# A change to a kernel

A Trainium2 kernel in raw Bass. Each change is traced through the code before it is run; then its result is given, and at the end why.

## The inputs

From the reference program:

~~~python
kernel_name = 'mk_gnn_preln_d4_gnn_r32_9c6296'
~~~

The reference program's inputs, by name, type and shape:

~~~text
x: float32 [3125, 128]
src: int32 [50000]
dst: int32 [50000]
edge_attr_16: float32 [50000, 16]
edge_attr_4: float32 [50000, 4]
edge_attr_8: float32 [50000, 8]
node_type_4: int32 [3125]
L1_gnn_W1: float32 [160, 128]
L1_gnn_b1: float32 [128]
L1_gnn_W2: float32 [128, 128]
L1_gnn_b2: float32 [128]
L2_gnn_W_l: float32 [128, 128]
L2_gnn_b_l: float32 [128]
L2_gnn_W_r: float32 [128, 128]
L2_gnn_b_r: float32 [128]
L2_gnn_att: float32 [4, 32]
L2_gnn_bias: float32 [128]
L3_gnn_W_up_s: float32 [32, 32]
L3_gnn_W_up_v: float32 [32, 32]
L3_gnn_W_r1: float32 [8, 8]
L3_gnn_W_r2: float32 [8, 128]
L3_gnn_W_dn_s: float32 [64, 64]
L3_gnn_W_dn_v: float32 [64, 32]
L3_gnn_W_sk_s: float32 [4, 32, 64]
L3_gnn_W_sk_v: float32 [4, 32, 32]
~~~

## The kernel

This version passes the check below. Parts that the changes do not touch are left out, as marked.

~~~python
from contextlib import ExitStack
import concourse.bass as bass
from concourse import mybir
F32 = mybir.dt.float32
BF16 = mybir.dt.bfloat16
I32 = mybir.dt.int32
F32R = mybir.dt.float32r
ALU = mybir.AluOpType
ACT = mybir.ActivationFunctionType
AX = mybir.AxisListType.X
P = 128
NODES, D = 3125, 128
# ... lines 13 to 16 left out
NV = NT + NBLK - 1
VB = 5
NB = NV // VB
DEPTH = 3
# ... lines 21 to 25 left out
LAST = ((NB - 1) % DEPTH, (NB - 1) // DEPTH)
VG = -(-NV // P)
VW = VG * P
HEADS, C = 4, 32
# ... lines 30 to 40 left out
MSG = 256
# ... lines 42 to 64 left out
SA = 17
# ... lines 66 to 77 left out
assert NB * VB == NV and (NB - PEEL) % DEPTH == 0 and AV <= BANKS - 1 and AB * AV < GA * P and SLOTS % 2 == 0 and NVA == NT + SUBS - 1 and SPAN * P <= 4096 and SUBS % PER_BLK == 0 and OBLK == 2 and OVER < P
def gnn_program(nc, x, edge_ids, last_dst, edge_attrs, species, w1a, w1b, b1, w2, row_params, wlr, wup,
                wr1, wr2, wdn_a, wdn_b, wsk, out):
    ctx = ExitStack()
    with ctx:
# ... lines 83 to 86 left out
        def dram(name, shape, dt=F32):
            return nc.dram_tensor(name, shape, dt).ap()
# ... lines 89 to 97 left out
        X = sb("X", [P, NBLK, D])
# ... lines 99 to 112 left out
        SCR = place("SCR", [P, 7688])
# ... lines 114 to 118 left out
        G = place("G", [P, DEPTH, VB, D])
        OH = place("OH", [P, DEPTH, VB, P])
# ... lines 121 to 128 left out
        block_words = sb("block_words", [1, NB], I32)
# ... lines 130 to 159 left out
        PS = ctx.enter_context(nc.psum_tensor("PS", [P, 8, 512], F32))
        PSF = PS[:, :, :].rearrange("p a b -> p (a b)")
        def view(t, offset, dims, parts=P, dt=None):
            t, at = t if isinstance(t, tuple) else (t, 0)
            width = 1
            for n in t.shape[1:]:
                width *= n
            return bass.AP(t, offset + at, [[width, parts]] + [list(d) for d in dims])
# ... lines 168 to 187 left out
        def exact(at, dims, parts=P):
            tensor, offset = at
            name = [n for n, u in (("HB", HB), ("RX", RX), ("SCR", SCR), ("AT", AT), ("EI", EI), ("G", G), ("begins", begins)) if u is tensor][0]
# ... lines 191 to 198 left out
        KS = view(OH, 0, [[NVA + 1, 2], [1, NVA + 1]])
# ... lines 200 to 227 left out
        for i in range(LAYERS):
            nodes = list(range(NBLK)) if i % 2 else list(range(NBLK - 1, -1, -1))
            for b in list(range(NBLK, SBLK)) + nodes:
                n = len(STEPS)
                fetch, last = 0, -1
                if n < FIRST:
                    STEPS.append((i, b, None, 0, -1))
# ... lines 235 to 241 left out
                STEPS.append((i, b, slot, fetch, last))
# ... lines 243 to 246 left out
        BATCH_OF = [list(range(NB * (n - FIRST) // SPREAD, NB * (n + 1 - FIRST) // SPREAD)) if FIRST <= n < FULL else [] for n in range(N_STEP)]
        assert sum(BATCH_OF, []) == list(range(NB))
# ... lines 249 to 251 left out
        ACC = view(RX, 0, [[MSG, NBLK], [1, MSG]])
# ... lines 253 to 287 left out
        hot_fetches = lambda i: len(range(i, NB, FETCH_RING)) if i < FETCH_RING else 0
# ... lines 289 to 324 left out
        LASTM_AT = LAST_AT + P
        KEEP_AT = LASTM_AT + HEADS * len(GROUPS)
        DIF_AT, ARG_AT, FACTOR_AT = KEEP_AT + 8, KEEP_AT + 12, KEEP_AT + 16
        CARRY_AT = 7200
        assert FACTOR_AT + HEADS <= CARRY_AT and CARRY_AT + 2 * P <= SH * (NV + 1)
        PRE_AT, SUF_AT, SIDE_AT, STATIC_AT = 512, 1024, 1536, 1792
        ROW_W = NV + 1
        assert STATIC_AT + 3 * ROW_W <= NBLK * HW
        SCAN_AT = RADIAL_AT + RG * P
        assert SCAN_AT + 4 * ROW_W <= 7688
        DENS, Z_PS = NPAD, 7 * 512
        assert DENS + 8 * NBLK <= Z_PS
        STARTS = [g * P + p0 for g, p0, _ in GROUPS]
        SIZE = [min(SB, NV - SB * j) for j in range(NS)]
        GROUP_OF = [max(i for i in range(len(GROUPS)) if STARTS[i] <= SB * j) for j in range(NS)]
        FIRST_SUM = [GROUP_OF.index(i) for i in range(len(GROUPS))]
        RATED = [-(-(g * P + p1) // SB) for g, p0, p1 in GROUPS]
        assert all(v % SB == 0 for v in STARTS)
        SUM_STEPS = []
        for j, i in enumerate(GROUP_OF):
            k = RATED[i] + 6
            if j:
                here = SUM_STEPS[-1]
                full = SUM_STEPS.count(here) >= (3 if here >= NS else 2 if here % 4 == 3 else 1)
                k = max(k, here + (1 if full or GROUP_OF[j - 1] != i else 0))
            SUM_STEPS.append(k)
        N_STEPS = SUM_STEPS[-1] + 2
        assert all(SUM_STEPS[FIRST_SUM[i]] < RATED[i + 1] + 5 for i in range(len(GROUPS) - 1))
        sums_at = lambda k: [j for j in range(NS) if SUM_STEPS[j] == k]
        group_at = lambda k, d: [i for i in range(len(GROUPS)) if RATED[i] + 1 + d == k]
        def rows_of(t, first, n, offset, dims):
            t, at = t if isinstance(t, tuple) else (t, 0)
            width = 1
            for m in t.shape[1:]:
                width *= m
            return bass.AP(t, first * width + offset + at, [[width, n]] + [list(d) for d in dims])
        def back_rows(j):
            return AT, RB_AT + j % BACK * SB * D
        PAD = 96
        assert 2 * SB * PAD <= NBLK * 32 and DENS + 8 * (NBLK - 1) + PAD <= Z_PS
        def padded(j):
            return means, j % 2 * SB * PAD
        def OHS(j):
            return view(AT, SPECIES_AT + NPAD + SPECIES * OUTW + j % DEPTH * SB * P, [[P, SB], [1, P]])
        self_exp = view(SCR, 0, [[1, 2 * HEADS * NBLK]])
        static = lambda i, at, n, step=1: view(HB, STATIC_AT + i * ROW_W + at, [[step, n]], 4)
        scan = lambda i, at, n, step=1: view(SCR, SCAN_AT + i * ROW_W + at, [[step, n]], 4)
        carry = lambda i, at, n: view(AT, CARRY_AT + i * P + at, [[1, n]], 4)
        M_AT = 0
        C_AT = DEPTH * VB * MSG
        T_AT = C_AT + VB * C
        U_AT = T_AT + 3 * VB * C
        CH_AT = U_AT + VB * C
        W_AT = CH_AT + DEPTH * P
        AC_AT = NBLK * OUTW
        SKIP_AT = SPECIES_AT + NPAD
        HM_AT = SKIP_AT + SPECIES * OUTW
        assert HM_AT + 2 * SPECIES * 2 * P <= SH * (NV + 1)
        SKIP_STEP = 3
        assert SKIP_STEP * (NBLK + 1) < NB - DEPTH
        KEPT = 20
# ... lines 386 to 391 stand in the diff
        def s(name):
            if name not in S:
                S[name] = sem(name)
            return S[name]
        block = ctx.enter_context(nc.Block())
        def batches(eng, body):
            for k in range(NB):
                body(k, k % DEPTH, k // DEPTH)
        uses = lambda p: (NB - 1 - p) // DEPTH + 1
        def before(p, m):
            return (p - 1, m) if p else (DEPTH - 1, m - 1)
        def late(k, n):
            return not (isinstance(k, int) and k < n)
        def written(n):
            return 16 * CHUNKS * n
        def load_all(eng):
            for t, a in ((w1a_s, w1a), (w1b_s, w1b), (b1_s, b1), (w2_s, w2), (wlr_s, wlr), (wup_s, wup),
                         (wr2_s, wr2), (wdna_s, wdn_a), (wdnb_s, wdn_b)):
                eng.dma_start(t[:], a).then_inc(s("weights_loaded"), 16)
            eng.dma_start(rows_s[:], row_params.partition_broadcast(P)).then_inc(s("weights_loaded"), 16)
        W_ALL = 10 * 16
        HALVES = ((0, 13), (13, NBLK))
        END_PARTS = ((0, 8), (8, 15), (15, 20), (20, NBLK))
        turn_bank = lambda n, g: g if n else (0, 1, 7)[g % 3]
        passes = ["score", "conv"]
        @block.sync
        def _(sp):
            sp.dma_start(rowi[:, 0:NT], last_dst).then_inc(s("last_loaded"), 16)
            sp.wait_ge(s("constants_made"), 1)
            sp.dma_start(X[:, 0:NBLK - 1, :], x[0:(NBLK - 1) * P, :].rearrange("(b p) d -> p b d", p=P)).then_inc(s("x_loaded"), 16)
            sp.dma_start(X[0:NODES - (NBLK - 1) * P, NBLK - 1, :], x[(NBLK - 1) * P:NODES, :]).then_inc(s("x_loaded"), 16)
            sp.wait_ge(s("blocks_turned"), 1)
            sp.dma_start(block_of_visit, vrow[:, 0:P]).then_inc(s("blocks_out"), 16)
            sp.wait_ge(s("blocks_out"), 16)
            sp.dma_start(rowi[:, 2 * NT:2 * NT + VW], block_of_visit.rearrange("g v -> (g v)").rearrange("(o n) -> o n", o=1)).then_inc(s("blocks_in"), 16)
            def store_radial_rows(g):
                sp.wait_ge(s(f"attrs_in{g % 2}"), 16 * (g // 2 + 1))
                sp.dma_start(radial_rows[g * P:(g + 1) * P, :], view(SCR, (g % 2) * N_ATTR * P + 20 * P, [[1, 8 * P]])).then_inc(s(f"radial_rows_stored{g % 2}"), 16)
            for g in range(2):
                store_radial_rows(g)
            sp.wait_ge(s("kinds_ready"), 1)
            for g in range(VG):
                sp.dma_start(dst_in_block[g * P * P:(g + 1) * P * P].rearrange("(p n) -> p n", p=P),
                             view(RX, 20 * P + g * P // 2, [[1, P // 2]]).bitcast(mybir.dt.int16)).then_inc(s("near_stored"), 16)
            for g in range(2, VG):
                store_radial_rows(g)
            sp.wait_ge(s("fill_copied_act"), N_FILL)
            sp.dma_start(vector_rows, view(AT, (SH + 1) * (NV + 1), [[1, 3 * (NV + 1)]])).then_inc(s("vectors_moved"), 16)
            sp.wait_ge(s("stores_planned"), 1)
            for b in range(SBLK):
                copied = sp.value_load(store_words[0:1, b:b + 1], min_val=PER_BLK // 2, max_val=SLOTS // 2) if b < NBLK else SLOTS // 2
                sp.wait_ge(s("pair_copied"), copied)
                at = b % RING * P if b < NBLK else (RING + b - NBLK) * P
                m = ROWS_OF[b]
                sp.dma_start(adjacency[b][:, 0:NBLK * m].rearrange("p (c n) -> p c n", c=NBLK), wide(at, m).bitcast(F32)).then_inc(s(f"block_moved{b % RING}"), 16)
            for r in range(RING):
                sp.wait_ge(s(f"block_moved{r}"), 16 * stored(r))
            sp.wait_ge(s("vectors_moved"), 16)
            for n, (i, b, slot, fetch, last) in enumerate(STEPS):
                if n == 2 * SBLK + RING + 1:
                    sp.wait_ge(s("block_updated"), 2 * NBLK)
# ... lines 453 to 464 left out
            sp.wait_ge(s("attrs_summed"), NB)
            sp.dma_start(view(AT, SPECIES_AT + NPAD + SPECIES * OUTW, [[1, VW]], 1).bitcast(I32),
                         block_of_visit.rearrange("g v -> (g v)").rearrange("(o n) -> o n", o=1)).then_inc(s("blocks_in"), 16)
            for i in range(2):
# ... lines 469 to 473 left out
                if i == 0:
                    sp.wait_ge(s("attrs_summed"), NB)
# ... lines 476 to 503 left out
                if i == 1:
                    def load_hidden(k, p, m):
                        if late(k, DEPTH):
# ... lines 507 to 510 left out
            for piece_no, (b0, b1) in enumerate(END_PARTS):
# ... lines 512 to 518 left out
        def _(pool):
# ... lines 520 to 559 left out
            for k in range(NB):
# ... lines 561 to 576 left out
            for i, name in ((1, "conv"),):
                pool.wait_ge(s("table_written"), written(i + 1))
                def gather(k, p, m):
                    if late(k, DEPTH):
# ... lines 581 to 587 left out
        def _(act):
# ... lines 589 to 685 left out
                        copy_means(g)
                for g in range(GRP):
                    if n == FULL + 4 + (g + 1) // 3:
                        copy_picked(g)
            norm_part(1)
            act.wait_ge(s("weights_loaded"), W_ALL)
            for g in range(7):
                w = min(4, NBLK - 4 * g) * P
                act.wait_ge(s("hidden_made"), g + 1)
                act.activation(hid[:, g * 512:g * 512 + w], PS[:, 2 + g % 5, 0:w], ACT.Identity, bias=b1_s[:, 0:1]).then_inc(s("hidden_biased"), 1)
            norm_part(2)
            def sum_one_hot(j):
                v, n = SB * j, SIZE[j]
                if j >= DEPTH:
                    act.wait_ge(s("sum_done"), j - DEPTH + 1)
                hot = OHS(j)
                for q in range(n):
                    ins = act.activation(hot[:, q], iota[:], ACT.Abs, bias=view(EI, 3 * VW + v + q, [[1, 1]]), scale=-1.0)
                ins.then_inc(s("sum_distance"), 1)
                i = GROUP_OF[j]
                act.wait_ge(s("probs_ready"), i + 1)
                act.wait_ge(s("maxima_placed"), 2 * i + 1)
                if j >= 2:
                    act.wait_ge(s("sum_done"), j - 1)
                act.copy(view(*padded(j), [[PAD, n], [HEADS, 2], [1, HEADS]]), view(HT, v * HEADS, [[HEADS, n], [MS_AT, 2], [1, HEADS]]))
                act.wait_ge(s("sum_distance"), j + 1)
                hot = hot.rearrange("p a b -> p (a b)")[:, 0:n * P]
                act.activation(hot, hot, ACT.Relu, bias=1.0, scale=-1.0).then_inc(s("sum_hot"), 1)
            act.wait_ge(s("sum_words_made"), 1)
            for k in range(N_STEPS):
                if 1 <= k <= RG // 2:
                    act.wait_ge(s("hidden_pre_made"), k)
                    act.activation(view(SCR, RADIAL_AT + (k - 1) * 256, [[1, 256]]), PS[:, 5, 0:256], ACT.Silu,
                                   scale=8.0 ** -0.5).then_inc(s("radial_hidden_ready"), 1)
                for i in group_at(k, 4):
                    if i:
                        act.wait_ge(s("maxima_placed"), 2 * i)
                        act.activation(view(AT, FACTOR_AT, [[1, HEADS]]), view(AT, ARG_AT, [[1, HEADS]]), ACT.Exp).then_inc(s("factor_ready"), 1)
                for j in sums_at(k):
                    sum_one_hot(j)
                for i in group_at(k, 3):
                    g, p0, p1 = GROUPS[i]
                    probs = view(HT, STARTS[i] * HEADS, [[1, (p1 - p0) * HEADS]])
                    act.wait_ge(s("below_max"), 2 * i + 2)
                    act.activation(probs, probs, ACT.Exp).then_inc(s("probs_ready"), 1)
            act.wait_ge(s("self_below_max"), 1)
            act.activation(self_exp, self_exp, ACT.Exp).then_inc(s("self_prob_ready"), 1)
            for half, (b0, b1) in enumerate(HALVES):
                act.wait_ge(s("elu_arg"), half + 1)
                act.activation(XR[:, b0:b1, :], H[:, b0:b1, :], ACT.Relu, scale=-1.0).then_inc(s("elu_exp"), 1)
                act.wait_ge(s("elu_exp"), 2 * half + 1)
                act.activation(XR[:, b0:b1, :], XR[:, b0:b1, :], ACT.Exp, scale=-1.0).then_inc(s("elu_exp"), 1)
            norm_part(3)
            for g in range(1, 7, 2):
                act.wait_ge(s("up_made"), g + 1)
                act.activation(view(RX, XL_AT + g * 512, [[1, 4 * P]]), PS[:, g, :], ACT.Copy, scale=32.0 ** -0.5).then_inc(s("up_copied_act"), 1)
            def conv(k, p, m):
                if late(k, 1):
                    weights_and_hot(k - 1, before(p, m)[0])
            def weights_and_hot(k, p):
# ... lines 746 to 752 stand in the diff
                b = k // SKIP_STEP - 1
                if k % SKIP_STEP == 1 and 0 <= b < NBLK:
                    act.wait_ge(s("skip_made"), b + 1)
                    act.activation(skip_sum(b), PS[:, 7, 0:OUTW], ACT.Copy, scale=0.5 * 32.0 ** -0.5).then_inc(s("skip_copied"), 1)
                act.wait_ge(s("conv_distance"), k + 1)
                oh = OH[:, p].rearrange("p a b -> p (a b)")
                act.activation(oh, oh, ACT.Relu, bias=1.0, scale=-1.0).then_inc(s("conv_hot"), 1)
            batches(act, conv)
            weights_and_hot(NB - 1, LAST[0])
            def gate_part(piece_no):
                b0, b1 = END_PARTS[piece_no]
                gates = view(SCR, b0 * OUTW, [[OUTW, b1 - b0], [1, 64]])
                act.wait_ge(s("update_ready"), piece_no + 1)
                act.activation(gates, gates, ACT.Silu).then_inc(s("gates_ready"), 1)
            for b in range(NBLK):
                act.wait_ge(s("acc_turned"), b + 1)
                if b >= 4:
                    act.wait_ge(s("update_made"), b - 3)
                act.activation(view(SCR, AC_AT + (b % 4) * 256, [[1, 256]]), PS[:, b % 4, 0:256], ACT.Copy, scale=SUM_SCALE).then_inc(s("final_copied"), 1)
                for piece_no, (b0, b1) in enumerate(END_PARTS[:-1]):
                    if b == b1 + 2:
                        gate_part(piece_no)
            gate_part(len(END_PARTS) - 1)
        @block.vector
        def _(dve):
            steps = [0]
            def done(ins):
                steps[0] += 1
                ins.then_inc(s("dve_step"), 1)
                dve.wait_ge(s("dve_step"), steps[0])
            def mark(ins):
                steps[0] += 1
                ins.then_inc(s("dve_step"), 1)
                return steps[0]
            def node_stats(n, b):
                if n == 1:
                    return view(self_score, 6 * b, [[1, 6]]) if b < 16 else view(node_max, 6 * (b - 16), [[1, 6]])
                return view(RX, XL_AT + 6 * b, [[1, 6]])
            def norm(n):
                to = H0[:, :, 0:D] if n == 0 else H
                mean_var = view(RX, XL_AT + 6 * NBLK, [[2, NBLK], [1, 2]])
                if n != 1:
                    for b in range(NBLK):
                        ins = dve.bn_stats(node_stats(n, b), X[:, b, :])
                    done(ins)
                for b in range(NBLK):
                    ins = dve.bn_aggr(mean_var[:, b], node_stats(n, b))
                done(ins)
                dve.tensor_scalar(small[:, 3, :], mean_var[:, :, 1], LN_EPS, None, ALU.add).then_inc(s("var_ready"), 1)
                dve.wait_ge(s("std_ready"), n + 1)
                done(dve.reciprocal(small[:, 5, :], small[:, 4, :]))
                dve.scalar_tensor_tensor(small[:, 2, :], mean_var[:, :, 0], -1.0, small[:, 5, :], ALU.mult, ALU.mult).then_inc(s("norm_scales"), 1)
                for b in range(4 * ACT_GROUPS, NBLK):
                    ins = dve.tensor_scalar(to[:, b, :], X[:, b, :], mean_var[:, b, 0:1], small[:, 5, b:b + 1], ALU.subtract, ALU.mult)
                done(ins)
                rest = to[:, 4 * ACT_GROUPS:NBLK, :]
                dve.tensor_scalar(rest, rest, 0.0, None, ALU.max).then_inc(s("normed_dve"), 1)
            def turned_h(n):
                for g in range(7):
                    w = min(4, NBLK - 4 * g) * P
# ... lines 813 to 918 left out
            done(dve.tensor_copy(block_words[:], view(begins, B0, [[VB, NB]], 1).bitcast(I32)))
            for q in range(1, VB):
                done(dve.tensor_scalar(rowi[:, 0:NB], view(begins, B0 + q, [[VB, NB]], 1).bitcast(I32), 5 * q, None, ALU.logical_shift_left))
                done(dve.tensor_tensor(block_words[:], block_words[:], rowi[:, 0:NB], ALU.bitwise_or))
# ... lines 923 to 950 left out
            dve.tensor_copy(view(EI, 2 * VW + 3, [[VB, NB]]).bitcast(I32), view(EI, 2 * VW + 3, [[VB, NB]]))
# ... lines 952 to 991 left out
            def attr_batch(k):
# ... lines 993 to 999 left out
                half = lambda at: view(G, at, [[SA, VB], [1, SA]])
# ... lines 1001 to 1006 left out
                split = mark(dve.tensor_scalar(half(HIGH_AT).bitcast(I32), attrs(SA).bitcast(I32), 12, 12, ALU.logical_shift_right,
# ... lines 1008 to 1010 left out
                split = mark(dve.tensor_tensor(half(LOW_AT), attrs(SA), half(HIGH_AT), ALU.subtract))
# ... lines 1012 to 1038 left out
            def update_node(n):
# ... lines 1040 to 1056 left out
                added = dve.scalar_tensor_tensor(X[:, b, :], scratch, 1.0 / (1.0 + i), X[:, b, :], ALU.mult, ALU.add)
                if i < LAYERS - 1:
                    added = mark(added)
                    dve.wait_ge(s("dve_step"), split)
                    dve.tensor_tensor(exact(low(1 - p, b), [[1, D]]), scratch, part(high(1 - p, b)), ALU.subtract).then_inc(s("block_updated"), 1)
                    dve.wait_ge(s("dve_step"), added)
                else:
                    added.then_inc(s("block_updated"), 1)
# ... lines 1065 to 1067 left out
            def attr_means():
                dve.wait_ge(s("attrs_summed"), NB)
# ... lines 1070 to 1135 left out
            def hot_by_dst(k):
# ... lines 1137 to 1140 left out
                dve.tensor_scalar(view(OH, k % DEPTH * VB * P, [[1, w]]), near(k % DEPTH)[:, 0:w], tv[:, 0, 0:1], None, ALU.is_equal).then_inc(s("z_hot"), 1)
# ... lines 1142 to 1149 left out
            def rate(k):
# ... lines 1151 to 1163 left out
                for d, piece in enumerate((scan_visits, carry_over, take_carries, below_maxima, place_maxima)):
                    for i in group_at(k, d):
                        piece(i)
                if k < NS:
                    dve.wait_ge(s("z_read"), k + 1)
                    rows = z(k, [[1, n * D]])
                    leaky.append(mark(dve.scalar_tensor_tensor(rows, rows, 0.2, rows, ALU.mult, ALU.max)))
# ... lines 1171 to 1283 left out
            def rescale(i):
# ... lines 1285 to 1291 left out
                acc = PSF[:, bass.ds(at, D)].rearrange("p (h c) -> p h c", h=HEADS)
                dve.tensor_tensor(acc, acc, view(AT, FACTOR_AT, [[1, HEADS], [0, C]]), ALU.mult)
# ... lines 1294 to 1315 left out
                    begin(k)
                if k == RG // 2 + 1:
                    dve.wait_ge(s("radial_hidden_ready"), RG // 2)
                    dve.memset(PS[:, 5, :], 0.0).then_inc(s("sums_zeroed"), 1)
                for j in sums_at(k):
                    if j in FIRST_SUM[1:]:
                        rescale(GROUP_OF[j])
                    weigh(j)
            sums8 = view(PS, DENS, [[8, NBLK], [1, 8]])
            old, own = (view(SCR, j * HEADS * NBLK, [[HEADS, NBLK], [1, HEADS]]) for j in range(2))
            done(dve.tensor_tensor(old, self_score[:], view(no_edges, 0, [[1, NBLK], [0, HEADS]]), ALU.mult))
            dve.wait_ge(s("sum_done"), NS)
            done(dve.tensor_tensor(old, old, sums8[:, :, 4:8], ALU.add))
            done(dve.tensor_tensor(node_max[:], self_score[:], old, ALU.max))
            dve.tensor_tensor(own, self_score[:], node_max[:], ALU.subtract)
            dve.tensor_tensor(old, old, node_max[:], ALU.subtract).then_inc(s("self_below_max"), 1)
            dve.wait_ge(s("self_prob_ready"), 1)
            done(dve.tensor_tensor(node_max[:], old, sums8[:, :, 0:4], ALU.mult))
            done(dve.tensor_tensor(node_max[:], node_max[:], own, ALU.add))
            done(dve.tensor_scalar(node_max[:], node_max[:], 1e-16, None, ALU.add))
            done(dve.reciprocal(node_max[:], node_max[:]))
            dve.tensor_tensor(self_prob[:], own, node_max[:], ALU.mult)
            done(dve.tensor_tensor(node_max[:], old, node_max[:], ALU.mult))
            for half, (b0, b1) in enumerate(HALVES):
                n = b1 - b0
                heads = lambda t: t[:, b0:b1, :].rearrange("p b (h c) -> p b h c", h=HEADS)
                factor = lambda t: view(t, b0 * HEADS, [[HEADS, n], [1, HEADS], [0, C]])
                h_half, x_half = H[:, b0:b1, :], X[:, b0:b1, :]
                weighted = view(RX, b0 * D, [[D, n], [1, D]])
                dve.tensor_tensor(heads(H), heads(XL), factor(self_prob), ALU.mult)
                done(dve.tensor_tensor(heads(XR), view(PS, b0 * D, [[D, n], [C, HEADS], [1, C]]), factor(node_max), ALU.mult))
                dve.tensor_tensor(h_half, h_half, weighted, ALU.add).then_inc(s("elu_arg"), 1)
                dve.wait_ge(s("elu_arg"), half + 1)
                done(dve.scalar_tensor_tensor(x_half, h_half, 0.0, x_half, ALU.max, ALU.add))
            for half, (b0, b1) in enumerate(HALVES):
                dve.wait_ge(s("elu_exp"), 2 * half + 2)
                ins = dve.scalar_tensor_tensor(X[:, b0:b1, :], XR[:, b0:b1, :], -1.0, X[:, b0:b1, :], ALU.add, ALU.add)
            done(ins)
            norm(3)
            turned_h(2)
            for g in range(7):
                w = min(4, NBLK - 4 * g) * P
                if g % 2 == 0:
                    dve.wait_ge(s("up_made"), g + 1)
                    dve.tensor_scalar(view(RX, XL_AT + g * 512, [[1, w]]), PS[:, g, 0:w], 32.0 ** -0.5, None, ALU.mult).then_inc(s("up_copied"), 1)
                if (4 * g + w // P) // CB > 4 * g // CB:
                    dve.wait_ge(s("up_copied"), g // 2 + 1)
                    dve.wait_ge(s("up_copied_act"), (g + 1) // 2)
                    dve.memset(small[:, 6, g:g + 1], 0.0).then_inc(s("table_ready"), 1)
            def by_species(g):
                w = min(2, NBLK - 2 * g) * P
                for kind in range(SPECIES):
                    ins = dve.scalar_tensor_tensor(view(AT, HM_AT + (g % 2 * SPECIES + kind) * 2 * P, [[1, w]]),
                                                   view(AT, SPECIES_AT + g * 2 * P, [[1, w]]), float(kind),
                                                   view(HT, g * 2 * P, [[1, w]]), ALU.is_equal, ALU.mult)
                ins.then_inc(s("by_species"), 1)
            dve.wait_ge(s("species_ready"), 1)
            by_species(0)
            by_species(1)
            dve.wait_ge(s("table_written"), written(2))
            done(dve.memset(view(RX, 0, [[1, NBLK * MSG]]), 0.0))
# ... lines 1377 to 1400 stand in the diff
                dve.wait_ge(s("conv_weights"), k + 1)
                dve.tensor_tensor(view(SCR, T_AT, [[96, VB], [C, 3], [1, C]]), view(G, g0 + C, [[D, VB], [C, 3], [1, C]]),
# ... lines 1403 to 1431 stand in the diff
                dve.wait_ge(s("update_made"), b + 1)
                dve.scalar_tensor_tensor(view(SCR, b * OUTW, [[1, OUTW]]), PS[:, 4 + b % 4, 0:OUTW], 0.5 * 32.0 ** -0.5, skip_sum(b), ALU.mult, ALU.add).then_inc(s("update_copied"), 1)
                if b + 1 in [b1 for b0, b1 in END_PARTS]:
                    dve.wait_ge(s("update_copied"), b + 1)
                    dve.memset(small[:, 7, :], 0.0).then_inc(s("update_ready"), 1)
                for piece_no, (b0, b1) in enumerate(END_PARTS):
                    if b != min(b1 + 2, NBLK - 1):
                        continue
                    at = lambda c, dims: view(SCR, b0 * OUTW + c, [[OUTW, b1 - b0]] + dims)
                    dve.wait_ge(s("gates_ready"), piece_no + 1)
                    for i3 in range(3):
                        ins = dve.tensor_tensor(at(64 + 32 * i3, [[1, 32]]), at(64 + 32 * i3, [[1, 32]]), at(32, [[1, 32]]), ALU.mult)
                    done(ins)
                    dve.tensor_tensor(X[:, b0:b1, 0:32], X[:, b0:b1, 0:32], at(0, [[1, 32]]), ALU.add)
                    xv = view(X, b0 * D + 32, [[D, b1 - b0], [3, 32], [1, 3]])
                    dve.tensor_tensor(xv, xv, at(64, [[1, 32], [32, 3]]), ALU.add).then_inc(s("result_ready"), 1)
        @block.tensor
        def _(pe):
            def turn_h(n):
                for b in range(NBLK):
                    if b % 4 == 0:
                        if n == 0 and b >= 12:
                            pe.wait_ge(s("ht_ready"), b // 4 - 2)
                        if b < 4 * ACT_GROUPS:
                            pe.wait_ge(s("normed_act"), ACT_GROUPS * (n + 1) + b // 4 + 1)
                        elif b == 4 * ACT_GROUPS:
                            pe.wait_ge(s("normed_dve"), n + 2)
                    ins = pe.transpose(PS[:, turn_bank(n, b // 4), (b % 4) * P:(b % 4 + 1) * P], H[:, b, :], ident[:])
                    if b % 4 == 3 or b == NBLK - 1:
                        ins.then_inc(s("h_turned"), 1)
            pe.wait_ge(s("constants_made"), 8)
            pe.wait_ge(s("merge_ready"), 1)
            pe.matmul(PS[:, 2, 0:NT], ones_row[:], last_of_tile, start=True, stop=True)
            pe.matmul(PS[:, 3, 0:NT], ones_row[:], sub_of_tile, start=True, stop=True).then_inc(s("merge_spread"), 1)
            pe.wait_ge(s("ends_ready"), 1)
            pe.matmul(PS[:, 0, 0:NT], ones_row[:], rowf[:, 0:NT], start=True, stop=True).then_inc(s("ends_spread"), 1)
            pe.wait_ge(s("merge_found"), 1)
            pe.wait_ge(s("constants_made"), 12)
            for g in range(GA):
                row = PS[0:1, 3, g * P:(g + 1) * P] if g < 4 else PS[0:1, 1, 3 * P:4 * P]
                pe.matmul(row, stv[:, 4, g:g + 1], ident[:], start=True, stop=True)
            for g in range(2):
                ins = pe.matmul(PS[0:1, 1, (g + 1) * P:(g + 2) * P], stv[:, 2, g:g + 1], ident[:], start=True, stop=True)
                ins = pe.matmul(PS[0:1, 2, g * P:(g + 1) * P], stv[:, 6, g:g + 1], ident[:], start=True, stop=True)
            ins.then_inc(s("merge_turned"), 1)
            pe.wait_ge(s("blocks_ready"), 1)
            pe.transpose(PS[0:4, 1, 0:P], tv[:, 4, :], ident[:]).then_inc(s("blocks_in_psum"), 1)
            pe.wait_ge(s("blocks_turned"), 1)
            def turn_fills(first, last):
                for f in range(first, last):
                    g, j = FILLS[f]
                    if j == 2:
                        pe.wait_ge(s(f"attrs_in{g % 2}"), 16 * (g // 2 + 1))
                    if f == KINDS_AT:
                        pe.wait_ge(s("kinds_ready"), 1)
                        pe.wait_ge(s("keys_copied"), GA)
                    if nth(f) >= 4:
                        last = max(i for i in range(f) if fill_bank(i) == fill_bank(f))
                        pe.wait_ge(s("fill_copied_act"), last + 1)
                    n = 4 if j != 1 else 1
# ... lines 1492 to 1508 left out
            for k in range(AB):
                _, words = nc.values_load_multi_w_load_instructions(bank_words[0:1, k * BANK_W:(k + 1) * BANK_W], engines=[mybir.EngineType.PE], min_val=0, max_val=(BANKS - 1) * 512,
                                                                    skip_runtime_bounds_check_because="a masked and shifted bank number, or the count of a slot")
# ... lines 1512 to 1548 left out
            for n, (i, b, slot, fetch, last) in enumerate(STEPS):
# ... lines 1550 to 1557 left out
                for j, c in enumerate(order):
                    if i and n % SBLK == 0 and j in (0, NBLK - 2):
                        pe.wait_ge(s("block_updated"), NBLK * i - (2 if j == 0 else 0))
                    ins = pe.matmul(PS[0:m, n % 2, 0:2 * w], (adj(slot) if slot is not None else first_adj(b))(c, m), both(i % 2, c, w), start=j == 0, stop=j == NBLK - 1 and not node)
# ... lines 1562 to 1624 left out
            def turned(k):
# ... lines 1626 to 1632 left out
                for q in range(SIZE[k]):
                    b = (word >> (5 * q)) & 31
                    ins = pe.matmul(view(PS, Z_PS + q * P, [[1, P]]), view(OH, (k % DEPTH * VB + q) * P, [[1, P]]),
# ... lines 1636 to 1679 left out
                ins.then_inc(s("turned_out"), 1)
            def turn_maxima(i, k):
                g, p0, p1 = GROUPS[i]
                n = min(P, NV - g * P)
                pe.wait_ge(s("to_turn"), 3 * i + 3)
                pe.wait_ge(s("z_read"), min(k + 1, NS))
                for h in range(HEADS):
                    ins = pe.transpose(view(PS, Z_PS + h * P, [[1, n]]), view(HB, PRE_AT + h * P, [[1, P]], n), ident[0:n, 0:n])
                ins.then_inc(s("turned_out"), 1)
            def spread_shift(i, k):
                if i == 0:
                    return
                pe.wait_ge(s("below_max"), 2 * i + 1)
                pe.wait_ge(s("z_read"), min(k + 1, NS))
                pe.matmul(view(PS, Z_PS + 8, [[1, HEADS]]), view(AT, LAST_AT, [[1, P]]), view(AT, LASTM_AT + (i - 1) * HEADS, [[1, HEADS]]), start=True, stop=True)
                pe.matmul(view(PS, Z_PS + 12, [[1, HEADS]]), ones_row[:], view(HT, MS_AT + STARTS[i] * HEADS, [[1, HEADS]], 1),
                          start=True, stop=True).then_inc(s("shift_made"), 1)
            pe.wait_ge(s("xl_copied"), 7)
            pe.wait_ge(s("xr_copied"), 7)
            pe.wait_ge(s("sum_words_made"), 1)
            turned(0)
            spread_ends()
            for k in range(N_STEPS + 1):
                for d, turn in enumerate((turn_scores, turn_ends, turn_carries, turn_maxima, spread_shift)):
                    for i in group_at(k, d):
                        turn(i, k)
                if k + 1 < NS:
                    turned(k + 1)
                for j in sums_at(k - 1):
                    weighted_sums(j)
            turn_h(2)
            for b in range(NBLK):
                if b % 4 == 0:
                    pe.wait_ge(s("ht_ready"), 14 + b // 4 + 1)
                ins = pe.matmul(PS[:, b // 4, (b % 4) * P:(b % 4 + 1) * P], HTF[:, b * P:(b + 1) * P], wup_s[:], start=True, stop=True)
                if b % 4 == 3 or b == NBLK - 1:
                    ins.then_inc(s("up_made"), 1)
            pe.wait_ge(s("up_copied"), 4)
            pe.wait_ge(s("up_copied_act"), 3)
            def conv(k, p, m):
                pe.wait_ge(s(f"hidden_back{p}"), 16 * (m + 1))
                if late(k, 1):
                    pe.wait_ge(s("conv_weights"), k)
                for q, n in ((0, 4), (4, 1)):
                    ins = pe.matmul(view(PS, 5 * 512 + q * P, [[1, n * P]]), view(SCR, CH_AT + p * P, [[1, P]], 8 * VB),
                                    view(wr2_s, q * P, [[1, n * P]], 8 * VB), start=True, stop=True)
                ins.then_inc(s("conv_weights_made"), 1)
                if late(k, 2):
                    sums(k - 2, before(*before(p, m))[0])
                b = k // SKIP_STEP - 1
                if k % SKIP_STEP == 0 and 0 <= b < NBLK:
                    skip(b)
            def skip(b):
                if b:
                    pe.wait_ge(s("skip_copied"), b)
                pe.wait_ge(s("by_species"), b // 2 + 1)
                for kind in range(SPECIES):
                    ins = pe.matmul(PS[:, 7, 0:OUTW], view(AT, HM_AT + (b // 2 % 2 * SPECIES + kind) * 2 * P + b % 2 * P, [[1, P]]),
                                    view(AT, SKIP_AT + kind * OUTW, [[1, OUTW]]), start=kind == 0, stop=kind == SPECIES - 1)
                ins.then_inc(s("skip_made"), 1)
# ... lines 1740 to 1750 stand in the diff
            def update(b):
                if b >= 4:
                    pe.wait_ge(s("update_copied"), b - 3)
                ps = PS[:, 4 + b % 4, :]
                pe.wait_ge(s("final_copied"), b + 1)
                sums_t = lambda j: view(SCR, AC_AT + (b % 4) * 256 + j * P, [[1, P]])
                pe.matmul(ps[:, 0:96], sums_t(0), wdna_s[:], start=True, stop=False, skip_group_check=True)
                ins = pe.matmul(ps[:, 96:160], sums_t(1), wdnb_s[:], start=True, stop=True, skip_group_check=True)
                ins.then_inc(s("update_made"), 1)
            pe.wait_ge(s("messages_summed"), 1)
            for b in range(NBLK):
                if b >= 4:
                    pe.wait_ge(s("final_copied"), b - 3)
                for j in range(2):
                    ins = pe.transpose(PS[:, b % 4, j * P:(j + 1) * P], view(RX, b * MSG + j * P, [[1, P]]), ident[:])
                ins.then_inc(s("acc_turned"), 1)
                if b >= 2:
                    update(b - 2)
            update(NBLK - 2)
            update(NBLK - 1)
def kernel(x, src, dst, edge_attr_16, edge_attr_4, edge_attr_8, node_type_4, L1_gnn_W1, L1_gnn_b1, L1_gnn_W2, L1_gnn_b2,
           L2_gnn_W_l, L2_gnn_b_l, L2_gnn_W_r, L2_gnn_b_r, L2_gnn_att, L2_gnn_bias, L3_gnn_W_up_s, L3_gnn_W_up_v,
           L3_gnn_W_r1, L3_gnn_W_r2, L3_gnn_W_dn_s, L3_gnn_W_dn_v, L3_gnn_W_sk_s, L3_gnn_W_sk_v):
    import numpy as np
    import concourse.bacc as bacc
    from concourse.bass_utils import run_bass_kernel_spmd
    a = lambda t: np.ascontiguousarray(np.asarray(t))
    f32, i32 = np.float32, np.int32
    ids = np.full((3, NT * P), NPAD - 1, i32)
    ids[0, :EDGES], ids[1, :EDGES] = a(src), a(dst)
    ids[2, 1:], ids[2, 0] = ids[1, :-1], -1
    attrs = np.zeros((NT * P, N_ATTR), f32)
    attrs[:EDGES] = np.concatenate([a(edge_attr_16), a(edge_attr_4), a(edge_attr_8)], 1)
    types = np.zeros((NPAD,), i32)
    types[:NODES] = a(node_type_4)
    up = np.zeros((D, D), f32)
    up[0:32, 0:32] = a(L3_gnn_W_up_s)
    for i in range(3):
        up[32 + i::3, 32 + 32 * i:64 + 32 * i] = a(L3_gnn_W_up_v)
    skip = np.zeros((D, SPECIES, OUTW), f32)
    skip[0:32, :, 0:64] = a(L3_gnn_W_sk_s).transpose(1, 0, 2)
    for i in range(3):
        skip[32 + i::3, :, 64 + 32 * i:96 + 32 * i] = a(L3_gnn_W_sk_v).transpose(1, 0, 2)
    wr1 = np.zeros((8, VB, VB, 8), f32)
    wr2 = np.zeros((VB, 8, VB, P), f32)
    for q in range(VB):
        wr1[:, q, q, :] = a(L3_gnn_W_r1)
        wr2[q, :, q, :] = a(L3_gnn_W_r2)
    dn_a, dn_b = np.zeros((P, 96), f32), np.zeros((P, 64), f32)
    dn_a[0:64, 0:64] = a(L3_gnn_W_dn_s)
    dn_a[64:128, 64:96] = dn_b[0:64, 0:32] = dn_b[64:128, 32:64] = a(L3_gnn_W_dn_v)
    arrays = {
        "x": a(x),
        "edge_ids": a(ids.reshape(3, NT, P).transpose(1, 0, 2).reshape(NT, 3 * P)),
        "last_dst": a(ids[1, P - 1::P].reshape(1, NT)),
        "edge_attrs": a(attrs.reshape(NT, P, N_ATTR).transpose(0, 2, 1).reshape(NT, N_ATTR * P)),
        "species": types,
        "w1a": a(L1_gnn_W1)[0:D], "w1b": a(a(L1_gnn_W1)[D:D + 32]), "b1": a(L1_gnn_b1).reshape(D, 1), "w2": a(L1_gnn_W2),
        "row_params": np.concatenate([a(L1_gnn_b2), a(L2_gnn_att).reshape(-1), a(L2_gnn_bias), a(L2_gnn_b_l), a(L2_gnn_b_r)]),
        "wlr": a(np.concatenate([a(L2_gnn_W_l).T, a(L2_gnn_W_r).T], 1)),
# ... lines 1811 to 1814 left out
    handles = [nc.dram_tensor(f"in_{n}", v.shape, mybir.dt.from_np(v.dtype), kind="ExternalInput").ap() for n, v in arrays.items()]
    handles.append(nc.dram_tensor("out", (NODES, D), F32, kind="ExternalOutput").ap())
# ... lines 1817 to 1819 left out
~~~

## The check

Each version is built for the chip and then run in the instruction-level simulator with its race detector on. The run must end, and the outputs must be finite and agree with the reference within bounds. A version can fail by a data race, a semaphore race, a deadlock, NaN or inf, wrong values, a read of memory that it has not written, or a refusal by the build. The simulator fills memory that was never written with NaN and refuses most reads of bytes that still belong to an earlier tile.

## Change 1, to the kernel above

~~~diff
--- before.py
+++ after.py
@@ -386,6 +386,8 @@
         def skip_sum(b):
             return view(AT, (SH + 4) * (NV + 1) + b * OUTW, [[1, OUTW]]) if b < KEPT else view(HB, (b - KEPT) * OUTW, [[1, OUTW]])
         assert KEPT * OUTW <= (ROWS - SH - 4) * (NV + 1)
+        def message_bank(k, q):
+            return PS[:, q, k % 2 * MSG:(k % 2 + 1) * MSG]
         def bc(ap_tensor, offset, dims, parts=P):
             return view(ap_tensor, offset, dims, parts)
         S = {}
@@ -746,7 +748,7 @@
                 act.wait_ge(s("conv_weights_made"), k + 1)
                 act.copy(bc(SCR, W_AT + p * VB * P, [[1, VB * P]]), bc(PS, 5 * 512, [[1, VB * P]])).then_inc(s("conv_weights"), 1)
                 if late(k, DEPTH):
-                    act.wait_ge(s("message_sums"), VB * (k - DEPTH + 1))
+                    act.wait_ge(s("message_sums"), k - DEPTH + 1)
                 for q in range(VB):
                     ins = act.activation(OH[:, p, q, :], iota[:], ACT.Abs, bias=view(EI, 3 * VW + VB * k + q, [[1, 1]]), scale=-1.0)
                 ins.then_inc(s("conv_distance"), 1)
@@ -1377,24 +1379,25 @@
             def where_to_add(k):
                 word = dve.value_load(block_words[0:1, bass.ds(k, 1)])
                 at = [dve.snap(((word >> (5 * q)) & 31) * MSG, min_val=0, max_val=(NBLK - 1) * MSG) for q in range(VB)]
-                return at, [VB * k + q if k or q else None for q in range(VB)]
-            def add_up(k, q, at, adds):
-                if not late(k, 1):
+                return at
+            def add_up(j, q, at):
+                if j < 0:
                     return
                 acc = view(RX, at[q], [[1, MSG]])
-                dve.wait_ge(s("message_sums"), adds[q] + 1 if adds[q] is not None else 1)
-                if adds[q] is not None:
-                    dve.wait_ge(s("added"), adds[q])
-                dve.tensor_tensor(acc, acc, PS[:, q, 0:MSG], ALU.add).then_inc(s("added"), 1)
+                if q == 0:
+                    dve.wait_ge(s("message_sums"), j + 1)
+                if j or q:
+                    dve.wait_ge(s("added"), VB * j + q)
+                dve.tensor_tensor(acc, acc, message_bank(j, q), ALU.add).then_inc(s("added"), 1)
             ahead = []
             def message(k, p, m):
                 g0 = p * VB * D
                 m0 = M_AT + p * VB * MSG
                 w0 = W_AT + p * VB * P
                 y = lambda dims: view(AT, (SH + 1) * (NV + 1) + VB * k, dims)
-                at, adds = (ahead.pop() if ahead else where_to_add(k - 1)) if late(k, 1) else (None, None)
+                at = ahead.pop() if ahead else None
                 if late(k, DEPTH):
-                    dve.wait_ge(s("message_sums"), VB * (k - DEPTH + 1))
+                    dve.wait_ge(s("message_sums"), k - DEPTH + 1)
                 if not late(k, 1):
                     dve.wait_ge(s("vectors_moved"), 32)
                 dve.wait_ge(s(f"conv_gathered{p}"), 16 * VB * (m + 1))
@@ -1403,29 +1406,30 @@
                                   y([[1, VB], [NV + 1, 3], [0, C]]), ALU.mult)
                 dve.tensor_tensor(view(SCR, C_AT, [[C, VB], [1, C]]), view(G, g0, [[D, VB], [1, C]]), view(SCR, w0 + 64, [[P, VB], [1, C]]), ALU.mult).then_inc(s("conv_parts"), 1)
                 dve.tensor_tensor(view(SCR, m0, [[MSG, VB], [1, C]]), view(G, g0, [[D, VB], [1, C]]), view(SCR, w0, [[P, VB], [1, C]]), ALU.mult)
-                add_up(k, 0, at, adds)
+                add_up(k - 2, 0, at)
                 dve.wait_ge(s("conv_parts"), k + 1)
                 dve.tensor_tensor(view(SCR, m0 + 96, [[MSG, VB], [64, 3], [1, C]]), view(SCR, C_AT, [[C, VB], [0, 3], [1, C]]),
                                   y([[1, VB], [NV + 1, 3], [0, C]]), ALU.mult)
-                add_up(k, 1, at, adds)
+                add_up(k - 2, 1, at)
                 dve.tensor_reduce(view(SCR, U_AT, [[C, VB], [1, C]]), view(SCR, T_AT, [[96, VB], [1, C], [C, 3]]), AX, ALU.add).then_inc(s("conv_dot"), 1)
-                add_up(k, 2, at, adds)
+                add_up(k - 2, 2, at)
                 dve.tensor_tensor(view(SCR, m0 + 64, [[MSG, VB], [64, 3], [1, C]]), view(G, g0 + C, [[D, VB], [C, 3], [1, C]]),
                                   view(SCR, w0 + C, [[P, VB], [0, 3], [1, C]]), ALU.mult)
-                add_up(k, 3, at, adds)
+                add_up(k - 2, 3, at)
                 dve.wait_ge(s("conv_dot"), k + 1)
                 dve.scalar_tensor_tensor(view(SCR, m0 + C, [[MSG, VB], [1, C]]), view(SCR, U_AT, [[C, VB], [1, C]]), INV_SQRT3,
                                          view(SCR, w0 + 96, [[P, VB], [1, C]]), ALU.mult, ALU.mult).then_inc(s("messages_ready"), 1)
-                if k + 1 < NB:
-                    ahead.append(where_to_add(k))
-                add_up(k, 4, at, adds)
+                if k:
+                    ahead.append(where_to_add(k - 1))
+                add_up(k - 2, 4, at)
                 b = k // SKIP_STEP - 1
                 if k % SKIP_STEP == 0 and b >= 0 and b % 2 and b // 2 + 2 < 13:
                     dve.wait_ge(s("skip_made"), b + 1)
                     by_species(b // 2 + 2)
             batches(dve, message)
-            for q, at_adds in enumerate([where_to_add(NB - 1)] * VB):
-                add_up(NB, q, *at_adds)
+            for j, at in ((NB - 2, ahead.pop()), (NB - 1, where_to_add(NB - 1))):
+                for q in range(VB):
+                    add_up(j, q, at)
             dve.wait_ge(s("added"), NV)
             dve.memset(small[:, 7, :], 0.0).then_inc(s("messages_summed"), 1)
             for b in range(NBLK):
@@ -1740,11 +1744,11 @@
             def sums(k, p):
                 pe.wait_ge(s("messages_ready"), k + 1)
                 pe.wait_ge(s("conv_hot"), k + 1)
+                if late(k, 2):
+                    pe.wait_ge(s("added"), VB * (k - 1))
                 for q in range(VB):
-                    if late(k, 1):
-                        pe.wait_ge(s("added"), VB * (k - 1) + q + 1)
-                    ins = pe.matmul(PS[:, q, 0:MSG], OH[:, p, q, :], view(SCR, M_AT + (p * VB + q) * MSG, [[1, MSG]]), start=True, stop=True)
-                    ins.then_inc(s("message_sums"), 1)
+                    ins = pe.matmul(message_bank(k, q), OH[:, p, q, :], view(SCR, M_AT + (p * VB + q) * MSG, [[1, MSG]]), start=True, stop=True)
+                ins.then_inc(s("message_sums"), 1)
             batches(pe, conv)
             sums(NB - 2, before(*LAST)[0])
             sums(NB - 1, LAST[0])
~~~

### Trace

1. Hunks in order.
   - New `message_bank(k, q)`: bank q, columns 0–255 for even k and 256–511 for odd k. MSG = 256, fp32, so 1 KiB of a 2 KiB bank.
   - ACT: the reuse wait on OH slot p becomes `message_sums >= k - DEPTH + 1`.
   - DVE: `where_to_add` returns only offsets. `add_up(j, q, at)` waits for the whole batch at q = 0, chains on `added`, and reads `message_bank(j, q)`.
   - DVE `message`: `at` comes only from `ahead`, the reuse wait is rescaled, and adds lag by two batches instead of one.
   - DVE tail: drains batches NB-2 and NB-1.
   - PE `sums`: one `added` wait per batch, five matmuls into the selected halves, one increment of `message_sums` on the last.

2. Units of `message_sums`. It now counts batches. `ins.then_inc(s("message_sums"), 1)` sits after the q loop, on the fifth matmul. TensorE matmuls complete in program order, so value k+1 means all five of batch k are done. The printed waiters (ACT slot reuse, DVE slot reuse, `add_up`) all use batch counts, and no printed wait keeps the factor VB. The single PE producer leaves no ambiguous increment.

3. Slot reuse with DEPTH = 3. At k = 3, slot 0 of M_AT and OH is rewritten. Both DVE and ACT wait for `message_sums >= 1`, which is `sums(0)` complete. At k = 4 the wait is 2, meaning `sums(1)`. These are the exact previous users of the slots. The waits close this.

4. Address pipeline, by hand. k = 0: `ahead` is empty, `at = None`, `add_up(-2)` returns early, and `if k` appends nothing. k = 1: `at = None`, `add_up(-1)` returns, offsets of batch 0 are appended. k = 2: pops batch 0, uses it in `add_up(0, 0..4)`, and appends batch 1 before the last add. k = NB-1: pops NB-3 and appends NB-2. The tail pops NB-2 and loads NB-1. Every index matches, and all NB·5 = NV adds occur, so `dve.wait_ge(s("added"), NV)` can be met.

5. The add chain. For j = 0, q = 0 there is no `added` wait, and the memset of RX was closed by `done`. For j = 0, q = 1 the wait is 1; for j = 1, q = 0 it is 5. Each add waits for the previous add's completion, so a repeated `at[q]` in one block is not read stale.

6. Can it deadlock? `sums(k)` is issued in PE `conv(k+2)`, after the weights matmul for k+2. It needs `messages_ready >= k+1`, `conv_hot >= k+1` and `added >= 5*(k-1)`. At k = 2 that last is 5, supplied by `add_up(0, 0..4)` inside `message(2)`. Those need `message_sums >= 1`, from `sums(0)` in `conv(2)`, which needs only `message(0)` and hot 0. `message(2)` also needs `conv_weights >= 3`, which ACT gives after the weights matmul of `conv(2)`, issued before `sums(0)`. No cycle appears.
   At the end, `sums(NB-1)` needs `added >= 5*(NB-2)`, met by `message(NB-1)` adding NB-3. The tail adds then need NB-1 and NB, both produced. The order closes.

7. Same bytes in PSUM. `sums(k)` overwrites half k%2, last read by the adds of batch k-2. `added >= VB*(k-1)` means batches 0..k-2 are added. For k = 0 and k = 1 the earlier users are the up matmuls in banks 0–6, and PE waited for `up_copied >= 4` and `up_copied_act >= 3`. Byte hazards are closed. `start=True` clears the written-bits of the whole bank but leaves the other half's data. Nothing accumulates onto it, since each matmul is its own group, so values hold.

8. Same bank, other half. The question is whether PE may write one half while VectorE reads the other. The Trainium skill's PSUM page says that two engines on one bank and quadrant at once raise a collision error, disjoint columns included, and that guarding must be by bank and not by address. So an order between `sums(k)` bank q and `add_up(k-1, q)` bank q is needed.
   What PE waits for before `sums(k)`: `added >= 5*(k-1)`, covering adds through batch k-2 and not k-1.
   What DVE waits for before `add_up(k-1, 0)`: `message_sums >= k`, that is `sums(k-1)` finished. Nothing about `sums(k)`.

9. Concrete trip, k = 3. `sums(3)` writes banks 0–4, columns 256–511, once `messages_ready >= 4` and `added >= 10`. Both come from `message(3)`, the second from its `add_up(1, 4)`. DVE then goes into `message(4)`, whose adds are `add_up(2, q)`, reading banks 0–4, columns 0–255, after `message_sums >= 3`.
   Could another wait of `message(4)` put `sums(3)` first? Its slot wait is `message_sums >= 2`. `conv_weights >= 5` follows the weights matmul of `conv(4)`, while `sums(3)` is issued later, in `conv(5)`. `conv_gathered` belongs to the gathers. None gives the order.
   The opposite order is not given either: PE in `conv(5)` waits for `conv_weights >= 5`, and ACT's copy for that does not follow the adds of batch 2. So a write of bank q by PE and a read of bank q by DVE, all 128 partitions, are unordered.

10. Comparison with the removed waits. Before, PE waited per q for `added >= VB*(k-1)+q+1`, the add of batch k-1 in that bank, so write and read of a bank alternated. That ordering went away with the old line. It is lost for every k from 1 to NB-1, including the tail, where `sums(NB-1)` can run beside `add_up(NB-2, q)`.

11. Other operands. The DVE adds take one PSUM input and one SBUF input, and the matmul output is 256 fp32 columns within a bank. Both are legal. No space grows.

12. Weighing. Values, addresses, counts and progress all trace clean, and bytes never overlap unordered. The one fault is the shared bank: PE writing and VectorE reading opposite halves of banks 0–4 with no semaphore between them. The forecast is a race report of the PSUM bank kind, first possible between `sums(1)` and `add_up(0, q)`. The remaining doubt is whether the schedule or the detector brings the unordered pair to light.

Verdict before the run: it fails with a data race (chance of passing: 21 in 100).

### Result

The version failed with a data race.

~~~text
PsumBankConflict: PSUM bank conflict (core 0): DVE READ(PS) and the earlier PE WRITE(PS) both use PSUM bank 0, partitions 0-31, and nothing orders them: the earlier instruction is PE instruction #5722 and engine DVE is only synchronized with PE instructions through #5719.
Prior Instruction I-54980 :  PE Matmult wait:S[conv_hot]>=2 out=[dt.float32@PS_set+256:[[4096, 128], [1, 256]]] in=[dt.float32@SCR_set+1280:[[7688, 128], [1, 256]], dt.float32@OH_set+640:[[1920, 128], [1, 128]]] start_tensor_calc=True stop_tensor_calc=True tile_size=(128, 128) tile_position=(0, 0) 
Current Instruction I-20592 : DVE TensorTensor out=[dt.float32@RX_set:R[DVE_tmp_20599][[10056, 128], [1, 256]]] in=[dt.float32@RX_set:R[DVE_tmp_20599][[10056, 128], [1, 256]], dt.float32@PS_set:[[4096, 128], [1, 256]]] op=AluOpType.add  update:S[added]++1
~~~

## Trying a fix

Steps 8 and 12 found this fault: the PE write at `PS_set+256`, waiting for `conv_hot` 2, is `sums(1)`, `q` 0 (#5722); the DVE read is `add_up(0, 0)`, synchronized through #5719, the last matmul of `sums(0)`. Concurrent batches need separate banks; any bank left shared needs a wait.

~~~diff
--- before.py
+++ after.py
@@ -388,5 +388,5 @@
         assert KEPT * OUTW <= (ROWS - SH - 4) * (NV + 1)
         def message_bank(k, q):
-            return PS[:, q, k % 2 * MSG:(k % 2 + 1) * MSG]
+            return PS[:, k % 2 * 2 + q // 2 if q < VB - 1 else VB - 1, q % 2 * MSG:(q % 2 + 1) * MSG]
         def bc(ap_tensor, offset, dims, parts=P):
             return view(ap_tensor, offset, dims, parts)
@@ -1748,4 +1748,6 @@
                     pe.wait_ge(s("added"), VB * (k - 1))
                 for q in range(VB):
+                    if q == VB - 1 and late(k, 1):
+                        pe.wait_ge(s("added"), VB * k)
                     ins = pe.matmul(message_bank(k, q), OH[:, p, q, :], view(SCR, M_AT + (p * VB + q) * MSG, [[1, MSG]]), start=True, stop=True)
                 ins.then_inc(s("message_sums"), 1)
~~~

Even batches put `q` 0–3 in banks 0 and 1, odd ones in banks 2 and 3. Bank 4 is shared, so its matmul waits for `added` at `VB * k`, all adds of batch k-1. Those sit in `message(k + 1)` and need only `sums(k - 1)` and weights that `conv(k + 1)` made, so no cycle shows, the tail included. No PSUM space grows. A wait in left-out lines, or a fault hidden behind this one, remains the risk. Chance of passing: 88 in 100.

The patched version passed the check.

The run confirms that the patch cures the fault in the simulator; it was not run on a chip. Batch counts and the two-batch lag stay. The overlap is given up for `q` 4, whose matmul follows every add of batch k-1, as the add chain ends there. The forecast's "Those sit in `message(k + 1)`" fails at NB-1, where the tail adds NB-2, and "need only" omits `conv_gathered`.

## Why change 1 failed

The deciding rule, from the Trainium skill's PSUM page, is that accesses by two engines to one bank and quadrant must be ordered, disjoint columns included. Before the change, `VB * (k - 1) + q + 1` before each matmul from k = 1 on gave that order. A chip would be harmed when the accesses overlap: that page reports error 1004 and wrong read data (not run).

The trace in hindsight. The trace's forecast was right. Steps 8 and 9 decided it, and both hold; step 12 named the likely pair. Step 9's remark that `conv_gathered` gives no order rests on the left-out gather body. The result settles the doubt in step 12 about whether the detector sees the pair. The patched version keeps the batch counts and the two-batch lag, which supports steps 2 to 6 in the simulator.

To carry over. When a change puts two buffers in one PSUM bank or drops a per-bank wait, check that any two accesses of one bank and quadrant by different engines, reads and writes alike, are still ordered, even where their columns differ.
